# Last-batch step order of phase A, and the waits in front of the expert-weight loads into reused SBUF

A Trainium2 kernel in raw Bass, reviewed for correctness before it was run.

## The reference

~~~python
import numpy as np
import jax
import jax.numpy as jnp
def _softmax(x, axis=-1):
    return jax.nn.softmax(x, axis=axis)
def _gelu(x):
    return jax.nn.gelu(x, approximate=True)
def _silu(x):
    return jax.nn.silu(x)
def _sigmoid(x):
    return jax.nn.sigmoid(x)
def _layernorm(x, axis=-1, eps=1e-05):
    m = jnp.mean(x, axis=axis, keepdims=True)
    v = jnp.var(x, axis=axis, keepdims=True)
    return (x - m) / jnp.sqrt(v + eps)
def _scatter_add(tgt, idx, src, axis=0):
    return tgt.at[idx].add(src)
def _segment_sum(src, seg, n):
    return jax.ops.segment_sum(src, seg, n)
kernel_name = 'mk_prb_d1_jaxref_r4_f2f730'
def setup_inputs(seed: int=0):
    np.random.seed(seed)
    _w = jnp.asarray
    def _L0_attn_setup():
        import jax, jax.numpy as jnp
        import numpy as np
        D_MODEL = 256
        N_HEADS = 16
        HEAD_DIM = D_MODEL // N_HEADS
        ROPE_BASE = 10000.0
        def _rope(q, k):
            S, Dh = (q.shape[1], q.shape[-1])
            inv_freq = 1.0 / ROPE_BASE ** (jnp.arange(0, Dh, 2, dtype=jnp.float32) / Dh)
            t = jnp.arange(S, dtype=jnp.float32)
            freqs = jnp.outer(t, inv_freq)
            emb = jnp.concatenate([freqs, freqs], axis=-1)
            cos = jnp.cos(emb)[None, :, None, :]
            sin = jnp.sin(emb)[None, :, None, :]
            def rotate_half(v):
                v1, v2 = (v[..., :Dh // 2], v[..., Dh // 2:])
                return jnp.concatenate([-v2, v1], axis=-1)
            return (q * cos + rotate_half(q) * sin, k * cos + rotate_half(k) * sin)
        key = jax.random.key(seed)
        ks = jax.random.split(key, 5)
        B, S = (1, 1024)
        scale = 1.0 / np.sqrt(D_MODEL)
        x = jax.random.normal(ks[0], (B, S, D_MODEL), dtype=jnp.float32)
        Wq = jax.random.normal(ks[1], (D_MODEL, D_MODEL), dtype=jnp.float32) * scale
        Wk = jax.random.normal(ks[2], (D_MODEL, D_MODEL), dtype=jnp.float32) * scale
        Wv = jax.random.normal(ks[3], (D_MODEL, D_MODEL), dtype=jnp.float32) * scale
        Wo = jax.random.normal(ks[4], (D_MODEL, D_MODEL), dtype=jnp.float32) * scale
        return {'x': x, 'Wq': Wq, 'Wk': Wk, 'Wv': Wv, 'Wo': Wo}
    _L0_attn_in = _L0_attn_setup()
    def _L0_ffn_setup():
        import jax, jax.numpy as jnp
        import numpy as np
        TOPK = 4
        key = jax.random.key(seed)
        ks = jax.random.split(key, 9)
        B, T, D = (4, 512, 256)
        E, H = (32, 128)
        HS = H * TOPK
        s = lambda k, shape, fan: jax.random.normal(k, shape, dtype=jnp.float32) / np.sqrt(fan)
        return {'x': jax.random.normal(ks[0], (B, T, D), dtype=jnp.float32), 'router_w': s(ks[1], (E, D), D), 'router_bias': jnp.zeros((E,), dtype=jnp.float32), 'gate_w': s(ks[2], (E, H, D), D), 'up_w': s(ks[3], (E, H, D), D), 'down_w': s(ks[4], (E, D, H), H), 'sgate_w': s(ks[5], (HS, D), D), 'sup_w': s(ks[6], (HS, D), D), 'sdown_w': s(ks[7], (D, HS), HS)}
    _L0_ffn_in = _L0_ffn_setup()
    _d = {'L0_attn_x': _L0_attn_in['x'], 'L0_attn_Wq': _L0_attn_in['Wq'], 'L0_attn_Wk': _L0_attn_in['Wk'], 'L0_attn_Wv': _L0_attn_in['Wv'], 'L0_attn_Wo': _L0_attn_in['Wo'], 'L0_ffn_router_w': _L0_ffn_in['router_w'], 'L0_ffn_router_bias': _L0_ffn_in['router_bias'], 'L0_ffn_gate_w': _L0_ffn_in['gate_w'], 'L0_ffn_up_w': _L0_ffn_in['up_w'], 'L0_ffn_down_w': _L0_ffn_in['down_w'], 'L0_ffn_sgate_w': _L0_ffn_in['sgate_w'], 'L0_ffn_sup_w': _L0_ffn_in['sup_w'], 'L0_ffn_sdown_w': _L0_ffn_in['sdown_w']}
    _x0 = _d['L0_attn_x']
    _d['L0_attn_x'] = jax.random.normal(jax.random.fold_in(jax.random.key(seed), 1), (16, 512, 256), dtype=_x0.dtype)
    del _x0
    return _d
def reference(L0_attn_x, L0_attn_Wq, L0_attn_Wk, L0_attn_Wv, L0_attn_Wo, L0_ffn_router_w, L0_ffn_router_bias, L0_ffn_gate_w, L0_ffn_up_w, L0_ffn_down_w, L0_ffn_sgate_w, L0_ffn_sup_w, L0_ffn_sdown_w):
    def _L0_attn_ref(x, Wq, Wk, Wv, Wo):
        import jax, jax.numpy as jnp
        import numpy as np
        D_MODEL = 256
        N_HEADS = 16
        HEAD_DIM = D_MODEL // N_HEADS
        ROPE_BASE = 10000.0
        def _rope(q, k):
            S, Dh = (q.shape[1], q.shape[-1])
            inv_freq = 1.0 / ROPE_BASE ** (jnp.arange(0, Dh, 2, dtype=jnp.float32) / Dh)
            t = jnp.arange(S, dtype=jnp.float32)
            freqs = jnp.outer(t, inv_freq)
            emb = jnp.concatenate([freqs, freqs], axis=-1)
            cos = jnp.cos(emb)[None, :, None, :]
            sin = jnp.sin(emb)[None, :, None, :]
            def rotate_half(v):
                v1, v2 = (v[..., :Dh // 2], v[..., Dh // 2:])
                return jnp.concatenate([-v2, v1], axis=-1)
            return (q * cos + rotate_half(q) * sin, k * cos + rotate_half(k) * sin)
        B, S, _ = x.shape
        H, Dh = (N_HEADS, HEAD_DIM)
        q = (x @ Wq.T).reshape(B, S, H, Dh)
        k = (x @ Wk.T).reshape(B, S, H, Dh)
        v = (x @ Wv.T).reshape(B, S, H, Dh)
        q, k = _rope(q, k)
        scale = 1.0 / np.sqrt(Dh)
        scores = jnp.einsum('bqhd,bkhd->bhqk', q, k) * scale
        causal = jnp.triu(jnp.ones((S, S), dtype=bool), k=1)
        scores = jnp.where(causal, -jnp.inf, scores)
        attn = jax.nn.softmax(scores, axis=-1)
        out = jnp.einsum('bhqk,bkhd->bqhd', attn, v).reshape(B, S, H * Dh)
        return out @ Wo.T
    def _L0_ffn_ref(x, router_w, router_bias, gate_w, up_w, down_w, sgate_w, sup_w, sdown_w):
        import jax, jax.numpy as jnp
        import numpy as np
        TOPK = 4
        B, T, D = x.shape
        flat = x.reshape(B * T, D)
        logits = flat.astype(jnp.float32) @ router_w.T + router_bias
        scores = jax.nn.softmax(logits, axis=-1)
        topk_scores, topk_idx = jax.lax.top_k(scores, TOPK)
        topk_scores = topk_scores / jnp.clip(topk_scores.sum(axis=-1, keepdims=True), 1e-12, None)
        h = jax.nn.silu(jnp.einsum('nd,ehd->neh', flat, gate_w)) * jnp.einsum('nd,ehd->neh', flat, up_w)
        expert_out = jnp.einsum('neh,edh->ned', h, down_w)
        sel = jnp.take_along_axis(expert_out, topk_idx[:, :, None], axis=1)
        out = (sel * topk_scores.astype(flat.dtype)[:, :, None]).sum(axis=1)
        out = out + jax.nn.silu(flat @ sgate_w.T) * (flat @ sup_w.T) @ sdown_w.T
        return out.reshape(B, T, D)
    x = L0_attn_x
    xn = _layernorm(x, axis=-1)
    x = x + _L0_attn_ref(xn, L0_attn_Wq, L0_attn_Wk, L0_attn_Wv, L0_attn_Wo) + _L0_ffn_ref(xn, L0_ffn_router_w, L0_ffn_router_bias, L0_ffn_gate_w, L0_ffn_up_w, L0_ffn_down_w, L0_ffn_sgate_w, L0_ffn_sup_w, L0_ffn_sdown_w)
    return x
_drawn_inputs = setup_inputs
def setup_inputs(seed=0):
    import zlib
    import numpy as np
    out = dict(_drawn_inputs(seed))
    spreads = {'L0_ffn_router_bias': (0.0, 0.1)}
    factors = {}
    for name, (base, spread) in spreads.items():
        noise = np.random.default_rng([zlib.crc32(name.encode()), seed]).standard_normal(out[name].shape)
        drawn = base * np.exp(spread * noise) if base else spread * noise
        out[name] = jnp.asarray(drawn.astype(out[name].dtype))
    for name, factor in factors.items():
        out[name] = (out[name] * factor).astype(out[name].dtype)
    return out
~~~

## The kernel before

This version passed the check below.

Parts that the change does not touch are left out, as marked.

~~~python
from contextlib import ExitStack
import numpy as np
import concourse.bass as bass
from concourse import mybir
F32 = mybir.dt.float32
BF16 = mybir.dt.bfloat16
F32R = mybir.dt.float32r
I32 = mybir.dt.int32
U32 = mybir.dt.uint32
ALU = mybir.AluOpType
ACT = mybir.ActivationFunctionType
AX = mybir.AxisListType
P = 128
BATCH, SEQ, D = 16, 512, 256
NT = SEQ // P
KC = D // P
NH, DH = 16, 16
NG, GH = 4, 4
E, TOPK, HE, HS = 32, 4, 128, 512
NM = HS // P
TOKENS = BATCH * SEQ
NPART = 2
Q_PART = [0, 1, 0]
K_PART = [0, 0, 1]
NSTACK = len(Q_PART)
KROWS = NSTACK * DH
MROWS = KROWS + NPART
HALF = 64
NCH = 2 * KC
SCALE = DH ** -0.5
NEG = -1e30
ROW = D + 2
REGION = TOKENS - P
RB = REGION // P
CAP = REGION - P
CB = CAP // P
NBLOCK = TOKENS * TOPK // P + E
MARKS = (4, 8, 12, BATCH)
NPASS = len(MARKS)
HTOK = MARKS[-2] * SEQ
HTILE = HTOK // P
LTILE = TOKENS // P - HTILE
BLANK = E * RB + 3 * TOPK
N_CONSTS, N_EARLY, N_IDENT = 34, 32, 3
SKIP = 1 << 24
EPS = 1e-5
MAGIC = float(0x5F3759DF)
MAX_UNITS = [(0, 0, 2), (1, 0, 2), (2, 0, 1), (2, 1, 1), (3, 0, 1), (3, 1, 1)]
NU1 = len(MAX_UNITS)
S2_PIECES = [[(0, 0, 0)], [(0, 0, 1)], [(0, 1, 0), (3 * P, 3, 0)], [(0, 1, 1), (3 * P, 3, 1)], [(0, 2, 0), (2 * P, 2, 1)]]
NU2 = len(S2_PIECES)
def hold(eng, passed):
    eng.sem_inc(passed, 1)
ORDER = [
    ("s1", 0, 0), ("rankC",), ("gate", 0), ("s1", 0, 1), ("s1", 0, 2), ("gate", 1), ("gth", 0), ("s1", 0, 3),
    ("s1", 0, 4), ("copy", 0), ("copy", 1), ("up", 0), ("s1", 0, 5), ("gth", 1), ("negsplit", 0), ("s1", 1, 0),
    ("up", 1), ("scat", 0), ("s1", 1, 1), ("negT", 0), ("copy", 2), ("scat", 1), ("lnA",), ("gate", 2), ("s1", 1, 2),
    ("gth", 2), ("placeV",), ("s1", 1, 3), ("lnB",), ("gate", 3), ("up", 2), ("ent2",), ("s2", 0, 0), ("s2", 0, 1),
    ("gth", 3), ("copy", 3), ("lnC",), ("up", 3), ("s2", 0, 2), ("s2", 0, 3), ("s1", 1, 4), ("xT", 0), ("xT", 1),
    ("s1", 1, 5), ("xT", 2), ("xT", 3), ("s1", 2, 0), ("vr", 0), ("negsplit", 1), ("s1", 2, 1), ("s1", 2, 2),
    ("scat", 2), ("qk", 0), ("s2", 0, 4), ("negT", 1), ("scat", 3), ("s1", 2, 3), ("s1", 2, 4), ("av", 0, 0),
    ("s1", 2, 5), ("qk", 1), ("s2", 1, 0), ("s1", 3, 0), ("part0", 0), ("qk", 2), ("s2", 1, 1), ("negsplit", 2),
    ("s2", 1, 2), ("av", 0, 1), ("av", 0, 2), ("s2", 1, 3), ("s1", 3, 1), ("vr", 1), ("negT", 2), ("s1", 3, 2),
    ("s2", 1, 4), ("av", 0, 3), ("vr", 2), ("avT", 0), ("s1", 3, 3), ("s1", 3, 4), ("vr", 3), ("s1", 3, 5),
    ("negsplit", 3), ("s2", 2, 0), ("av", 1, 0), ("s2", 2, 1), ("negT", 3), ("s2", 2, 2), ("av", 1, 1), ("s2", 2, 3),
    ("av", 1, 2), ("av", 1, 3), ("s2", 2, 4), ("route",), ("avT", 1), ("part0", 1), ("qk", 3), ("s2", 3, 0),
    ("rank",), ("s2", 3, 1), ("av", 2, 0), ("s2", 3, 2), ("av", 2, 1), ("s2", 3, 3), ("av", 2, 2), ("exps",),
    ("rankA",), ("av", 2, 3), ("down", 0), ("s2", 3, 4), ("avT", 2), ("down", 1), ("av", 3, 0), ("av", 3, 1),
    ("av", 3, 2), ("rankB",), ("av", 3, 3), ("down", 2), ("part0", 2), ("avT", 3), ("down", 3), ("stack", 0),
    ("part0", 3), ("oproj", 0), ("stack", 1), ("oproj", 1),
]
LAST_ORDER = [
    ("rankC",), ("gate", 0), ("placeV",), ("copy", 0), ("scat", 0), ("s1", 0, 0), ("gth", 0), ("up", 0), ("s1", 0, 1),
    ("copy", 1), ("scat", 1), ("s1", 0, 2), ("gate", 1), ("s1", 0, 3), ("s1", 0, 4), ("gth", 1), ("up", 1),
    ("gate", 2), ("s1", 0, 5), ("negsplit", 0), ("gth", 2), ("s1", 1, 0), ("up", 2), ("s1", 1, 1), ("copy", 2),
    ("ent2",), ("negT", 0), ("scat", 2), ("copy", 3), ("scat", 3), ("gate", 3), ("gth", 3), ("up", 3), ("s2", 0, 0),
    ("s2", 0, 1), ("s2", 0, 2), ("s1", 1, 2), ("s1", 1, 3), ("s1", 1, 4), ("s2", 0, 3), ("s1", 1, 5), ("negsplit", 1),
    ("s2", 0, 4), ("negT", 1), ("s1", 2, 0), ("s1", 2, 1), ("av", 0, 0), ("av", 0, 1), ("s1", 2, 2), ("s2", 1, 0),
    ("av", 0, 2), ("av", 0, 3), ("s1", 2, 3), ("s1", 2, 4), ("s1", 2, 5), ("avT", 0), ("s2", 1, 1), ("s2", 1, 2),
    ("negsplit", 2), ("s2", 1, 3), ("s2", 1, 4), ("negT", 2), ("s1", 3, 0), ("s1", 3, 1), ("av", 1, 0), ("av", 1, 1),
    ("av", 1, 2), ("av", 1, 3), ("s1", 3, 2), ("s2", 2, 0), ("s1", 3, 3), ("s1", 3, 4), ("s2", 2, 1), ("avT", 1),
    ("s2", 2, 2), ("s2", 2, 3), ("s1", 3, 5), ("negsplit", 3), ("s2", 2, 4), ("negT", 3), ("av", 2, 0), ("av", 2, 1),
    ("av", 2, 2), ("av", 2, 3), ("s2", 3, 0), ("s2", 3, 1), ("avT", 2), ("s2", 3, 2), ("s2", 3, 3), ("s2", 3, 4),
    ("down", 0), ("down", 1), ("av", 3, 0), ("av", 3, 1), ("av", 3, 2), ("av", 3, 3), ("avT", 3), ("down", 2),
    ("down", 3), ("oproj", 0), ("oproj", 1),
]
def last_steps(order):
    s, piece = [], 0
    for step in order:
        s.append(step)
        if step == ("rankC",):
            s.append(("fill_rows",))
        if step[0] == "negT":
            s.append(("fill", step[1]))
        if step[0] == "s2" and step[1:] != (0, 0) and piece < GU_PIECES:
            s.append(("load_gu", piece))
            piece += 1
        if step == ("s2", NG - 1, NU2 - 1):
            s += [("load_d", k) for k in range(D_PIECES)]
    assert piece == GU_PIECES
    return s
GU_PIECES, D_PIECES = 16, 4
FIRST_STEPS = [("lnA",), ("lnB",), ("lnC",)] + [("xT", t) for t in range(NT)] + \
    [("loaded", 0), ("tables",), ("qk", 0), ("vr", 0), ("part0", 0), ("qk", 1), ("vr", 1), ("part0", 1),
     ("qk", 2), ("vr", 2), ("part0", 2), ("qk", 3), ("vr", 3), ("part0", 3),
     ("stack", 0), ("stack", 1), ("loaded", 1), ("route",), ("exps",),
     ("rank",), ("rankA",), ("rankB",)]
BANKS_OF = {"gate": ("gated",), "up": ("hidden",), "negT": ("neg_t",), "xT": ("xn_t",), "qk": ("rope",),
            "vr": ("logits",), "tables": ("cos_t", "sin_t"), "rank": ("ranked",)}
NEXT_STEPS = ("lnA", "lnB", "lnC", "xT", "tables", "qk", "vr", "part0", "stack", "route", "exps", "rank", "rankA",
              "rankB")
TIMES = {"gated": NM, "hidden": NM, "neg_t": NG, "attn": NG, "xn_t": NT, "rope": NCH, "logits": NT, "cos_t": 1, "sin_t": 1,
         "attn_t": 2, "ranked": 1, "row_max": NG * NU1, "probs": NG * NU2, "sums": 2}
def plans(steps, last_banks, last_units):
    banks, units, last_banks, last_units = {}, {}, list(last_banks), list(last_units)
    nb = nu = 0
    for step in steps:
        idx, ahead = step[1] if len(step) > 1 else 0, int(step[0] in NEXT_STEPS)
        for k, name in enumerate(BANKS_OF.get(step[0], ())):
            banks[step, k] = (nb, last_banks[nb])
            last_banks[nb] = (name, idx, ahead)
            nb = (nb + 1) % len(last_banks)
        if step[0] in ("s1", "s2") or step == ("down", 0):
            units[step] = (nu, last_units[nu])
            last_units[nu] = {"s1": ("row_max", idx * NU1 + step[-1], 0), "s2": ("probs", idx * NU2 + step[-1], 0),
                              "down": ("sums", 1, 0)}[step[0]]
            nu = (nu + 1) % len(last_units)
    return banks, units, last_banks, last_units
def one_later(last):
    return [u and (u[0], u[1], u[2] - 1) for u in last]
def block_kernel(nc, x, wqkvr, wo, wgu_s, wd_s, bias, wgu_e, wd_e, rope_cos, rope_sin, out):
    values = nc.dram_tensor("values", ((BLANK + 1) * P, ROW), F32, kind="Internal").ap()
    sum_dram = nc.dram_tensor("sum_dram", (TOKENS, D), F32, kind="Internal").ap()
    y_dram = nc.dram_tensor("y_dram", (TOKENS * TOPK, D), F32, kind="Internal").ap()
    ctx = ExitStack()
    with ctx:
        def sb(name, shape, dt=F32, where=None):
            return (where or ctx).enter_context(nc.sbuf_tensor(name, shape, dt))
        def sem(name):
            return ctx.enter_context(nc.semaphore(name))
        ident = sb("ident", [P, P])
        iota_e = sb("iota_e", [P, E])
        seen = sb("seen", [P, BATCH + 1, E])
        we_gu = sb("we_gu", [P, E * KC * 2 * HE])
        we_d = sb("we_d", [P, E * D])
        ps_g = [ctx.enter_context(nc.psum_tensor(f"ps_g{i}", [P, 512], F32)) for i in range(3)]
        ps_u = [ctx.enter_context(nc.psum_tensor(f"ps_u{i}", [P, 2, 512], F32)) for i in range(2)]
        ps_av = ctx.enter_context(nc.psum_tensor("ps_av", [P, 512], F32))
        phase_a(nc, sb, sem, ident, iota_e, seen, we_gu, we_d, ps_g, ps_u, ps_av, x, wqkvr, wgu_e, wd_e, wo, wgu_s, wd_s, bias,
                rope_cos, rope_sin, values, sum_dram)
        phase_bcd(nc, sb, sem, ident, iota_e, seen, we_gu, we_d, ps_g, ps_u, ps_av, values, sum_dram, y_dram, out)
def phase_a(nc, sb_, sem, ident, iota_e, seen, we_gu, we_d, ps_g, ps_u, ps_av, x, wqkvr, wgu_e, wd_e, wo, wgu_s, wd_s, bias,
            rope_cos, rope_sin, values, sum_dram):
    stack = ExitStack()
    counts = seen[:, BATCH, :]
    with stack:
        def sb(name, shape, dt=F32):
            return sb_(name, shape, dt, stack)
        def carve(space):
            used = [0]
            def take(shape, dt=F32):
                n = int(np.prod(shape[1:])) * (2 if dt == BF16 else 4) // 4
                used[0] += n
                ap = space[:, used[0] - n:used[0]]
                ap = ap.bitcast(BF16) if dt == BF16 else ap
                assert used[0] <= space.shape[1]
                names = ["d%d" % i for i in range(len(shape) - 1)]
                if len(names) == 1:
                    return ap
                return ap.rearrange("p (%s) -> p %s" % (" ".join(names), " ".join(names)),
                                    **dict(zip(names[1:], shape[2:])))
            return take
        in_gu, in_d = carve(we_gu), carve(we_d)
        w_qkvr = in_gu([P, KC, 3 * D + E])
        w_o = sb("w_o", [P, KC, D])
        w_gu = in_gu([P, KC, 2 * HS])
        w_d = sb("w_d", [P, NM, D])
        bias_bc = sb("bias_bc", [P, E])
        cos_t = in_gu([P, SEQ])
        sin_t = in_gu([P, SEQ])
        ident_r = sb("ident_r", [P, P], F32R)
        half_id = sb("half_id", [P, 3 * HALF], BF16)
        mask_qk = sb("mask_qk", [P, P], BF16)
        mask_kq = sb("mask_kq", [P, P], BF16)
        before = sb("before", [P, P], BF16)
        ones = sb("ones", [P, P], BF16)
        tri_f = sb("tri_f", [P, P])
        pad_row = sb("pad_row", [P, ROW])
        row_p = sb("row_p", [P, 1])
        fill_f = sb("fill_f", [1, E])
        LEAD = E // 2
        over = sb("over", [P, 2, LEAD + E])
        is_over = sb("is_over", [P, E])
        moved = sb("moved", [P, E])
        fill_row = sb("fill_row", [1, E], I32)
        xin = in_gu([P, NT, D])
        stats = sb("stats", [P, NT, 6])
        mv = sb("mv", [P, NT, 2])
        ve = sb("ve", [P, NT])
        rs = sb("rs", [P, NT])
        rs_t = sb("rs_t", [P, NT])
        xn = in_gu([P, NT, D])
        xn_t = in_gu([P, KC, SEQ])
        rp1 = in_d([P, 2, SEQ])
        rp2 = in_d([P, 2, SEQ])
        rq = in_d([P, 2, SEQ])
        parts = in_gu([P, NPART, NCH, SEQ])
        cos, sin = parts[:, 0, 0, :], parts[:, 0, 1, :]
        v_new = in_gu([P, NT, D])
        logits = sb("logits", [P, NT, E])
        q_st = sb("q_st", [P, NH // 2, SEQ], F32R)
        k_st = sb("k_st", [P, NH // 2, SEQ], F32R)
        v_pad = sb("v_pad", [P, NT, NH, 2 * DH])
        neg = sb("neg", [P, 2, NT, 2, 2])
        neg_p = sb("neg_p", [P, 2, NT, 2, NPART, 2], F32R)
        neg_t = sb("neg_t", [NPART * GH, 2, SEQ])
        probs = [in_d([P, NU2, 1024]), sb("probs1", [P, NU2, 1024])]
        av = sb("av", [P, SEQ])
        rden = sb("rden", [P, SEQ // 32])
        attn = sb("attn", [P, KC, SEQ])
        attn_t = sb("attn_t", [P, KC, SEQ])
        th = in_gu([P, 2, SEQ])
        gth = sb("gth", [P, SEQ])
        hid = sb("hid", [P, NM, SEQ])
        xres = sb("xres", [P, NT, D])
        osum = sb("osum", [P, NT, D])
        lg = sb("lg", [P, NT, E])
        top_v = sb("top_v", [P, NT, 8])
        top_i = sb("top_i", [P, NT, 8], U32)
        top_f = sb("top_f", [P, NT, TOPK])
        onehot = sb("onehot", [P, NT, TOPK, E])
        chosen = sb("chosen", [P, NT, E], BF16)
        ex = sb("ex", [P, NT, E + TOPK])
        exo = sb("exo", [P, NT, E + TOPK])
        zs = sb("zs", [P, 4, NT])
        pr4 = sb("pr4", [P, NT, TOPK])
        base = sb("base", [P, E])
        region = sb("region", [P, E])
        pos = sb("pos", [P, NT, E])
        slotf = sb("slotf", [P, NT * TOPK])
        slot = sb("slot", [P, NT * TOPK], I32)
        dest_f = sb("dest_f", [P, NT * TOPK])
        xs = in_gu([P, 2, TOPK, ROW])
        S = {n: sem(n) for n in TIMES}
        consts, w_front, weights, blank_set = sem("consts"), sem("w_front"), sem("weights"), sem("blank_set")
        xs_ready, slots = sem("xs_ready"), sem("slots")
        x_in, x_res, sum_out = sem("x_in"), sem("x_res"), sem("sum_out")
        stacked = [sem("stacked0"), sem("stacked1")]
        neg_rows = [sem("neg_rows0"), sem("neg_rows1")]
        scattered = [sem("scattered0"), sem("scattered1")]
        xn_ready, parts_ready, v_placed = sem("xn_ready"), sem("parts_ready"), sem("v_placed")
        v_ready = sem("v_ready")
        summed, part0_ready = sem("summed"), sem("part0_ready")
        passed_pool, passed_dve, passed_sp = sem("passed_pool"), sem("passed_dve"), sem("passed_sp")
        we_in, fill_chain, fill_ready, filled = sem("we_in"), sem("fill_chain"), sem("fill_ready"), sem("filled")
        neg_parts, tanh_done, av_out, exps, chosen_ready = \
            sem("neg_parts"), sem("tanh_done"), sem("av_out"), sem("exps"), sem("chosen_ready")
        pe = {n: sem("pe_" + n) for n in ("xT", "tables", "qk", "vr", "gate", "up", "s1", "negT", "s2", "av", "sum", "rank")}
        dve_front, dve_chain, ex_ready, rope1, rope2 = \
            sem("dve_front"), sem("dve_chain"), sem("ex_ready"), sem("rope1"), sem("rope2")
        STACK_DMAS = NSTACK * 2 * 2
        SCATTERS = 16 * TOPK * NT // 2
        def done(name, b, k):
            return b * TIMES[name] + k + 1
        block = stack.enter_context(nc.Block())
        body, tail = ORDER, last_steps(LAST_ORDER)
        def run(eng, handlers):
            def steps(order, b, nb, first, last_banks, last_units):
                bp, up, lb, lu = plans(order, last_banks, last_units)
                for step in order:
                    if step[0] in handlers:
                        handlers[step[0]](nb if step[0] in NEXT_STEPS else b, step, (bp, up, b, first))
                return lb, lu
            lb, lu = steps(FIRST_STEPS, 0, 0, True, [None] * 3, [None] * 2)
            lb, lu = steps(body, 0, 1, False, one_later(lb), lu)
            lb, lu = one_later(lb), one_later(lu)
            with eng.Fori(1, BATCH - 1) as b:
                assert (lb, lu) == tuple(map(one_later, steps(body, b, b + 1, False, lb, lu)))
            steps(tail, BATCH - 1, None, False, lb, lu)
        class Chain:
            def __init__(self, eng, s, per, passed):
# ... lines 282 to 291 left out
        def _(sp):
# ... lines 293 to 301 left out
            sp.dma_start(w_d[:, :, :], wd_s.rearrange("(c p) n -> p c n", p=P)).then_inc(weights, 16)
            wo_rows = wo.rearrange("(c s j d) n -> c j s d n", c=KC, s=2, j=GH)
            for c in range(KC):
                for j in range(GH):
                    sp.dma_start(w_o[2 * DH * j:2 * DH * (j + 1), c, :], wo_rows[c, j, :, :, :]).then_inc(weights, 16)
            def stack_rows(nb, step, env):
# ... lines 308 to 311 left out
                if not env[3]:
                    sp.wait_ge(pe["s2"], nb * NG * NU2 - (KC - 1 - c) * 2 * NU2)
                for k, (dst, which) in enumerate(((q_st, Q_PART), (k_st, K_PART))):
                    for s in range(NSTACK):
                        for a in range(2):
                            lo = HALF * a + DH * s
                            sp.dma_start(dst[lo:lo + DH, 4 * c:4 * c + 4, :].bitcast(F32),
                                         parts[a::2, which[s], 2 * c + k, :]).then_inc(stacked[c], 16)
            def x_load(nb):
                sp.wait_ge(xn_ready, NT * nb)
                sp.dma_start(xin[:, :, :], tokens(x, nb)).then_inc(x_in, 16)
            def gate(b, step, env):
                if step[1] == 0:
                    sp.wait_ge(S["sums"], 2 * b)
# ... lines 326 to 342 left out
            def fill(b, step, env):
# ... lines 344 to 347 left out
                for row in rows:
                    sp.dma_start(values[bass.ds(row, P), :], pad_row[:, :]).then_inc(filled, 16)
            run(sp, {"fill": fill, "loaded": loaded, "stack": stack_rows, "gate": gate, "negT": neg_store, "oproj": store})
            sp.wait_ge(sum_out, 16 * BATCH)
            sp.wait_ge(blank_set, 16)
            sp.wait_ge(filled, 16 * E)
        @block.gpsimd
        def _(pool):
# ... lines 356 to 404 left out
            def part1(nb, step, env):
                j = step[1]
                hold(pool, passed_pool)
                if not env[3]:
                    pool.wait_ge(stacked[j // 2], 16 * STACK_DMAS * nb)
                pool.wait_ge(part0_ready, NCH * nb + j + 1)
                pool.tensor_tensor(parts[:, 1, j, :].bitcast(F32R), rq[:, j % 2, :], parts[:, 0, j, :],
# ... lines 412 to 421 left out
            def loaded(b, step, env):
                if step[1] == 1:
                    const(pool.memset(pad_row[:, D:D + 1].bitcast(I32), SKIP))
                    assert made[0] == N_CONSTS
            run(pool, {"loaded": loaded, "qk": qkv, "part0": part1, "scat": scatter})
            for s in range(2):
                pool.wait_ge(scattered[s], SCATTERS * BATCH)
        @block.scalar
        def _(act):
            def xT(nb, step, env):
                t, bank = step[1], env[0][step, 0][0]
                act.wait_ge(pe["xT"], NT * nb + t + 1)
                if t == 0 and not env[3]:
                    act.wait_ge(pe["up"], NM * nb)
                nc.scalar.activation(xn_t[:, :, t * P:(t + 1) * P],
                                     ps_g[bank][:, 0:D].rearrange("p (c n) -> p c n", c=KC), ACT.Copy
                                     ).then_inc(S["xn_t"], 1)
            def qkv(nb, step, env):
# ... lines 440 to 447 left out
            def part0(nb, step, env):
                j = step[1]
                act.wait_ge(summed, NCH * nb + j + 1)
                if not env[3]:
                    act.wait_ge(stacked[j // 2], 16 * STACK_DMAS * nb)
                nc.scalar.activation(parts[:, 0, j, :].bitcast(F32R), rq[:, j % 2, :], ACT.Copy
                                     ).then_inc(part0_ready, 1)
# ... lines 455 to 458 left out
            def place_v(b, step, env):
                act.wait_ge(v_ready, NT * (b + 1))
                act.wait_ge(pe["av"], NG * b)
                nc.scalar.activation(v_pad[:, :, :, 0:DH], v_new[:].rearrange("p t (h r) -> p t h r", r=DH), ACT.Copy
                                     ).then_inc(v_placed, 1)
            def gate(b, step, env):
                m = step[1]
                act.wait_ge(pe["gate"], NM * b + m + 1)
                if m >= 2:
                    act.wait_ge(S["hidden"], done("hidden", b, m - 2))
                else:
                    act.wait_ge(S["hidden"], NM * b)
                nc.scalar.activation(th[:, m % 2, :], ps_g[env[0][step, 0][0]][:, :], ACT.Tanh, scale=0.5
                                     ).then_inc(tanh_done, 1)
            def copy(b, step, env):
                t = step[1]
                act.wait_ge(xn_ready, NT * (b + 1))
                act.wait_ge(scattered[t % 2], SCATTERS * b + 16 * TOPK * (t // 2))
                nc.scalar.activation(xs[:, t % 2, :, 0:D], xn[:, t:t + 1, :].broadcast_to([P, TOPK, D]), ACT.Copy
                                     ).then_inc(xs_ready, 1)
            def negT(b, step, env):
                g, bank = step[1], env[0][step, 0][0]
                act.wait_ge(pe["negT"], NG * b + g + 1)
                if g >= 2:
                    act.wait_ge(neg_rows[g % 2], 32 * (2 * b + g // 2))
                else:
                    act.wait_ge(neg_rows[g % 2], 32 * 2 * b)
                nc.scalar.activation(neg_t[:, g % 2, :].bitcast(F32R), ps_g[bank][0:NPART * GH, 0:SEQ],
                                     ACT.Copy).then_inc(S["neg_t"], 1)
            def s2(b, step, env):
                _, g, u = step
                act.wait_ge(pe["s2"], NG * NU2 * b + NU2 * g + u + 1)
                if u == 0:
                    act.wait_ge(pe["av"], NG * b + (g - 1 if g >= 2 else 0))
                nc.scalar.activation(probs[g % 2][:, u, :], ps_u[env[1][step][0]][:, :, :].rearrange("p a n -> p (a n)"),
                                     ACT.Exp, scale=SCALE).then_inc(S["probs"], 1)
            def exponentials(b, step, env):
                act.wait_ge(ex_ready, b + 1)
                nc.scalar.activation(exo[:, :, :], ex[:, :, :], ACT.Exp).then_inc(exps, 1)
            def load_gu(b, step, env):
                k, n = step[1], E // GU_PIECES
                if k == 0:
                    act.wait_ge(xn_ready, NT * BATCH)
                    act.wait_ge(xs_ready, NT * BATCH)
                    act.wait_ge(parts_ready, NCH * BATCH)
                    act.wait_ge(v_placed, BATCH)
                    act.wait_ge(S["hidden"], NM * BATCH)
                    for s in range(2):
                        act.wait_ge(scattered[s], SCATTERS * BATCH)
                    for c in range(KC):
                        act.wait_ge(stacked[c], 16 * STACK_DMAS * BATCH)
                act.dma_start(we_gu[:, k * n * KC * 2 * HE:(k + 1) * n * KC * 2 * HE].rearrange("p (e n) -> p e n", n=2 * HE),
                              wgu_e[k * n:(k + 1) * n, :, :].rearrange("e (c p) n -> p (e c) n", p=P)).then_inc(we_in, 16)
            def load_d(b, step, env):
                k, n = step[1], E // D_PIECES
                act.wait_ge(pe["av"], NG * BATCH - 1)
                act.dma_start(we_d[:, k * n * D:(k + 1) * n * D].rearrange("p (e n) -> p e n", n=D),
                              wd_e[k * n:(k + 1) * n, :, :].rearrange("e p n -> p e n")).then_inc(we_in, 16)
            def loaded(b, step, env):
                if step[1] == 1:
                    act.wait_ge(consts, N_EARLY)
            run(act, {"loaded": loaded, "xT": xT, "tables": tables, "vr": qkv, "gate": gate, "copy": copy, "part0": part0,
                      "placeV": place_v, "negT": negT, "s2": s2,
                      "exps": exponentials, "load_gu": load_gu, "load_d": load_d})
            act.wait_ge(we_in, 16 * (GU_PIECES + D_PIECES))
        @block.vector
        def _(dve):
            front = Chain(dve, dve_front, 2 + 3 + 3 * 3 + 6 + 7, passed_dve)
            back = Chain(dve, dve_chain, NG + NG + 5, passed_dve)
            late_n = [0]
            def late(ins):
                late_n[0] += 1
                ins.then_inc(fill_chain, 1)
                dve.wait_ge(fill_chain, late_n[0])
            def ln_a(nb, step, env):
                dve.wait_ge(x_in, 16 * (nb + 1))
                dve.wait_ge(xn_ready, NT * nb)
                for t in range(NT):
                    ins = nc.vector.bn_stats(stats[:, t, :], xin[:, t, :])
                front.link(nb, ins, apart=True)
                for t in range(NT):
# ... lines 540 to 572 left out
            def gated(b, step, env):
                m = step[1]
                bank = env[0][("gate", m), 0][0]
                dve.wait_ge(tanh_done, NM * b + m + 1)
                dve.wait_ge(S["hidden"], NM * b + m)
                nc.vector.scalar_tensor_tensor(out=gth[:], in0=th[:, m % 2, :], scalar=1.0, in1=ps_g[bank][:, :],
                                               op0=ALU.add, op1=ALU.mult).then_inc(S["gated"], 1)
            def hidden(b, step, env):
                m, bank = step[1], env[0][step, 0][0]
                dve.wait_ge(S["gated"], done("gated", b, m))
                dve.wait_ge(pe["up"], NM * b + m + 1)
                dve.wait_ge(pe["sum"], 2 * b)
                nc.vector.scalar_tensor_tensor(out=hid[:, m, :], in0=gth[:], scalar=0.5,
                                               in1=ps_g[bank][:, :], op0=ALU.mult, op1=ALU.mult
                                               ).then_inc(S["hidden"], 1)
            def s1(b, step, env):
                _, g, u = step
                i, k0, nk = MAX_UNITS[u]
                ps = ps_u[env[1][step][0]]
                n = (i + 1) * P
                if u == 0:
                    dve.wait_ge(neg_parts, NG * b + max(0, g - 1))
                dve.wait_ge(pe["s1"], NG * NU1 * b + NU1 * g + u + 1)
                nc.vector.tensor_reduce(neg[:, g % 2, i, :, k0:k0 + nk],
                                        ps[:, :, 0:nk * n].rearrange("p a (k n) -> p a k n", n=n), AX.X, ALU.max,
                                        negate=True).then_inc(S["row_max"], 1)
            def negsplit(b, step, env):
                g = step[1]
                dve.wait_ge(S["row_max"], done("row_max", b, NU1 * g + NU1 - 1))
                dve.wait_ge(pe["negT"], NG * b + max(0, g - 1))
                dve.wait_ge(neg_parts, NG * b + g)
                n_ = neg[:, g % 2, :, :, :].rearrange("p t a k -> p (t a) k")
                np_ = neg_p[:, g % 2, :, :, :, :].rearrange("p t a r k -> p (t a) r k")
                back.link(b, nc.vector.tensor_copy(np_[:, :, 0, :], n_))
                nc.vector.tensor_tensor(np_[:, :, 1, :], n_, np_[:, :, 0, :].bitcast(F32), ALU.subtract
                                        ).then_inc(neg_parts, 1)
            def avT(b, step, env):
                g = step[1]
                c, s = g // 2, g % 2
                dve.wait_ge(pe["av"], NG * b + g + 1)
                dve.wait_ge(S["attn"], NG * b + g)
                nc.vector.transpose(av[:, :], ps_av[:, :]).then_inc(av_out, 1)
                dve.wait_ge(av_out, NG * b + g + 1)
                rows = av[:].rearrange("p (b c) -> p b c", c=2 * DH)
                back.link(b, nc.vector.reciprocal(rden[:], rows[:, :, DH]))
                if s == 0:
# ... lines 619 to 623 left out
                if s == 1:
                    dve.wait_ge(S["attn"], NG * b + g + 1)
                    dve.wait_ge(pe["sum"], 2 * b)
                    nc.vector.transpose(attn_t[:, c, :], attn[:, c, :]).then_inc(S["attn_t"], 1)
            def oproj(b, step, env):
                p_, u = step[1], env[1][("down", 0)][0]
                dve.wait_ge(pe["sum"], 2 * b + p_ + 1)
                if p_ == 0:
# ... lines 632 to 708 left out
            def rank_c(b, step, env):
                dve.wait_ge(S["ranked"], b + 1)
                if isinstance(b, int) and b == BATCH - 1:
                    moves()
                for s in range(2):
# ... lines 714 to 722 left out
                nc.vector.tensor_copy(slot[:], slotf[:]).then_inc(slots, 1)
            def ent2(b, step, env):
                for s in range(2):
                    dve.wait_ge(scattered[s], SCATTERS * b + 16 * TOPK)
# ... lines 727 to 734 left out
            def loaded(b, step, env):
                if step[1] == 0:
                    dve.wait_ge(w_front, 16 * 3)
                else:
                    dve.wait_ge(weights, 16 * 11)
                    dve.wait_ge(consts, N_EARLY)
                    nc.vector.tensor_scalar(region[:], iota_e[:], float(REGION), None, ALU.mult)
            run(dve, {"lnA": ln_a, "lnB": ln_b, "lnC": ln_c, "qk": qkv, "gth": gated, "up": hidden, "s1": s1, "negsplit": negsplit,
                      "avT": avT, "oproj": oproj, "route": route, "rankA": rank_a, "rankB": rank_b, "rankC": rank_c,
                      "ent2": ent2, "fill_rows": fill_rows, "loaded": loaded})
            back.closed()
        @block.tensor
        def _(pe_):
            def bank_of(step, k, env):
                bp, up, b, first = env
                bank, prev = bp[step, k]
                if prev is not None:
# ... lines 752 to 754 left out
            def unit_of(step, env):
                bp, up, b, first = env
                unit, prev = up[step]
                if prev is not None:
                    name, idx, ahead = prev
                    pe_.wait_ge(S[name], done(name, b + ahead - int(first), idx))
                return ps_u[unit]
            def xT(nb, step, env):
                t = step[1]
                ps = bank_of(step, 0, env)
                pe_.wait_ge(xn_ready, NT * nb + t + 1)
                for c in range(KC):
                    ins = nc.tensor.transpose(ps[:, c * P:(c + 1) * P], xn[:, t, c * P:(c + 1) * P], ident[:])
                ins.then_inc(pe["xT"], 1)
# ... lines 769 to 791 left out
            def hidden_part(name, k):
# ... lines 793 to 800 left out
                return handler
            def s1(b, step, env):
                _, g, u = step
                i, k0, nk = MAX_UNITS[u]
                ps = unit_of(step, env)
                if u == 0 and g % 2 == 0:
                    pe_.wait_ge(stacked[g // 2], 16 * STACK_DMAS * (b + 1))
                n = (i + 1) * P
                for k in range(nk):
# ... lines 810 to 813 left out
                for r in range(2):
                    for a in range(2):
                        rows, m = slice(HALF * a, HALF * (a + 1)), P - HALF * r
                        dst = ps[:, a, 0:nk * n].rearrange("p (k n) -> p k n", n=n)[:, :, n - m:n]
                        ins = nc.tensor.matmul(dst, half_id[rows, HALF - HALF * r:3 * HALF - HALF * r],
                                               mask_qk[rows, 0:m].rearrange("p (o n) -> p o n", o=1).broadcast_to([HALF, nk, m]),
                                               start=False, stop=(r == 1), skip_group_check=True)
                ins.then_inc(pe["s1"], 1)
            def negT(b, step, env):
                g = step[1]
                ps = bank_of(step, 0, env)
                pe_.wait_ge(neg_parts, NG * b + g + 1)
                for t in range(NT):
                    ins = nc.tensor.matmul(ps[0:NPART * GH, t * P:(t + 1) * P],
                                           neg_p[:, g % 2, t, :, :, :].rearrange("p a r k -> p (a r k)"), ident_r[:],
                                           start=(t == 0), stop=(t == NT - 1), skip_group_check=True)
                ins.then_inc(pe["negT"], 1)
            def s2(b, step, env):
                _, g, u = step
                ps = unit_of(step, env)
# ... lines 834 to 843 left out
                for r in range(2):
                    for a in range(2):
# ... lines 846 to 855 left out
                        ins = nc.tensor.matmul(dst, half_id[rows, HALF - HALF * r:3 * HALF - HALF * r], rhs,
                                               start=False, stop=(r == 1), skip_group_check=True)
                ins.then_inc(pe["s2"], 1)
            def av_(b, step, env):
                _, g, kt = step
# ... lines 861 to 873 left out
                if kt == NT - 1:
                    ins.then_inc(pe["av"], 1)
            def down(b, step, env):
                t = step[1]
                if t == 0:
# ... lines 879 to 881 left out
                for m in range(NM):
                    nc.tensor.matmul(ps[:, t // 2, (t % 2) * D:(t % 2 + 1) * D], hid[:, m, t * P:(t + 1) * P],
                                     w_d[:, m, :], start=(t % 2 == 0 and m == 0), stop=False, skip_group_check=True)
            def oproj(b, step, env):
                p_ = step[1]
                ps = ps_u[env[1][("down", 0)][0]]
                pe_.wait_ge(S["attn_t"], done("attn_t", b, KC - 1))
                for t in (2 * p_, 2 * p_ + 1):
                    for c in range(KC):
# ... lines 891 to 922 left out
NYS, NSUM = 4, 8
def phase_bc(nc, sb_, sem, ident, iota_e, seen, we_gu, we_d, ps_g, ps_u, ps_av, values, sum_dram, y_dram, sums, out, stored_h):
    stack = ExitStack()
    with stack:
# ... lines 927 to 930 left out
        VE = NPASS * E
# ... lines 932 to 950 left out
        NR = 16
# ... lines 952 to 975 left out
        BODY = 2 * NR
        LOOPS = (NBLOCK - 2 * NR) // BODY
        H0, EVERY = 3, 4
        PER, LAST = BODY // EVERY, NR // 2
# ... lines 980 to 1049 left out
        def _(act):
            def tanh(n, k, first):
                s = k % 2
                act.wait_ge(gu_ps, n + 1)
                if not (first and k < 2):
                    act.wait_ge(gate_sb, n - 1)
                nc.scalar.activation(tnh[s][:], ps_gu[s][:, 0:HE], ACT.Tanh, scale=0.5).then_inc(tanh_sb, 1)
            def hidden(n, k, first):
                s = k % 2
# ... lines 1059 to 1297 left out
def phase_d(nc, sb_, sem, y_dram, sums, out, stored_h):
    stack = ExitStack()
    with stack:
        NTILE = LTILE
        ND = 4
# ... lines 1303 to 1358 left out
def kernel(**inputs):
# ... lines 1360 to 1377 left out
    args = [nc.dram_tensor(k, v.shape, mybir.dt.from_np(v.dtype), kind="ExternalInput").ap() for k, v in arrays.items()]
    out = nc.dram_tensor("out", (TOKENS, D), F32, kind="ExternalOutput").ap()
# ... lines 1380 to 1383 left out
~~~

## The change

The last batch gets the same interleaving as the steady-state `ORDER`, with the next-batch steps (layer norm, QKV, routing) removed, so that its attention and shared-FFN work overlaps as well as it does in the loop. The scatters now fall later relative to the first `s2` steps. The wait for scatter completion is therefore moved from the first gate/up weight piece to the first piece that overlaps `xs` in `we_gu`. That piece is found from the carve offset `xs_at`, so earlier pieces can be loaded while scatters are still in flight.

~~~diff
--- before.py
+++ after.py
@@ -69,21 +69,21 @@
     ("av", 3, 2), ("rankB",), ("av", 3, 3), ("down", 2), ("part0", 2), ("avT", 3), ("down", 3), ("stack", 0),
     ("part0", 3), ("oproj", 0), ("stack", 1), ("oproj", 1),
 ]
 LAST_ORDER = [
-    ("rankC",), ("gate", 0), ("placeV",), ("copy", 0), ("scat", 0), ("s1", 0, 0), ("gth", 0), ("up", 0), ("s1", 0, 1),
-    ("copy", 1), ("scat", 1), ("s1", 0, 2), ("gate", 1), ("s1", 0, 3), ("s1", 0, 4), ("gth", 1), ("up", 1),
-    ("gate", 2), ("s1", 0, 5), ("negsplit", 0), ("gth", 2), ("s1", 1, 0), ("up", 2), ("s1", 1, 1), ("copy", 2),
-    ("ent2",), ("negT", 0), ("scat", 2), ("copy", 3), ("scat", 3), ("gate", 3), ("gth", 3), ("up", 3), ("s2", 0, 0),
-    ("s2", 0, 1), ("s2", 0, 2), ("s1", 1, 2), ("s1", 1, 3), ("s1", 1, 4), ("s2", 0, 3), ("s1", 1, 5), ("negsplit", 1),
-    ("s2", 0, 4), ("negT", 1), ("s1", 2, 0), ("s1", 2, 1), ("av", 0, 0), ("av", 0, 1), ("s1", 2, 2), ("s2", 1, 0),
-    ("av", 0, 2), ("av", 0, 3), ("s1", 2, 3), ("s1", 2, 4), ("s1", 2, 5), ("avT", 0), ("s2", 1, 1), ("s2", 1, 2),
-    ("negsplit", 2), ("s2", 1, 3), ("s2", 1, 4), ("negT", 2), ("s1", 3, 0), ("s1", 3, 1), ("av", 1, 0), ("av", 1, 1),
-    ("av", 1, 2), ("av", 1, 3), ("s1", 3, 2), ("s2", 2, 0), ("s1", 3, 3), ("s1", 3, 4), ("s2", 2, 1), ("avT", 1),
-    ("s2", 2, 2), ("s2", 2, 3), ("s1", 3, 5), ("negsplit", 3), ("s2", 2, 4), ("negT", 3), ("av", 2, 0), ("av", 2, 1),
-    ("av", 2, 2), ("av", 2, 3), ("s2", 3, 0), ("s2", 3, 1), ("avT", 2), ("s2", 3, 2), ("s2", 3, 3), ("s2", 3, 4),
-    ("down", 0), ("down", 1), ("av", 3, 0), ("av", 3, 1), ("av", 3, 2), ("av", 3, 3), ("avT", 3), ("down", 2),
-    ("down", 3), ("oproj", 0), ("oproj", 1),
+    ("s1", 0, 0), ("rankC",), ("gate", 0), ("s1", 0, 1), ("s1", 0, 2), ("gate", 1), ("gth", 0), ("s1", 0, 3),
+    ("s1", 0, 4), ("copy", 0), ("copy", 1), ("up", 0), ("s1", 0, 5), ("gth", 1), ("negsplit", 0), ("s1", 1, 0),
+    ("up", 1), ("scat", 0), ("s1", 1, 1), ("negT", 0), ("copy", 2), ("scat", 1), ("gate", 2), ("s1", 1, 2),
+    ("gth", 2), ("placeV",), ("s1", 1, 3), ("gate", 3), ("up", 2), ("ent2",), ("s2", 0, 0), ("s2", 0, 1), ("gth", 3),
+    ("copy", 3), ("up", 3), ("s2", 0, 2), ("s2", 0, 3), ("s1", 1, 4), ("s1", 1, 5), ("s1", 2, 0), ("negsplit", 1),
+    ("s1", 2, 1), ("s1", 2, 2), ("scat", 2), ("s2", 0, 4), ("negT", 1), ("scat", 3), ("s1", 2, 3), ("s1", 2, 4),
+    ("av", 0, 0), ("s1", 2, 5), ("s2", 1, 0), ("s1", 3, 0), ("s2", 1, 1), ("negsplit", 2), ("s2", 1, 2), ("av", 0, 1),
+    ("av", 0, 2), ("s2", 1, 3), ("s1", 3, 1), ("negT", 2), ("s1", 3, 2), ("s2", 1, 4), ("av", 0, 3), ("avT", 0),
+    ("s1", 3, 3), ("s1", 3, 4), ("s1", 3, 5), ("negsplit", 3), ("s2", 2, 0), ("av", 1, 0), ("s2", 2, 1), ("negT", 3),
+    ("s2", 2, 2), ("av", 1, 1), ("s2", 2, 3), ("av", 1, 2), ("av", 1, 3), ("s2", 2, 4), ("avT", 1), ("s2", 3, 0),
+    ("s2", 3, 1), ("av", 2, 0), ("s2", 3, 2), ("av", 2, 1), ("s2", 3, 3), ("av", 2, 2), ("av", 2, 3), ("down", 0),
+    ("s2", 3, 4), ("avT", 2), ("down", 1), ("av", 3, 0), ("av", 3, 1), ("av", 3, 2), ("av", 3, 3), ("down", 2),
+    ("avT", 3), ("down", 3), ("oproj", 0), ("oproj", 1),
 ]
 def last_steps(order):
     s, piece = [], 0
     for step in order:
@@ -168,8 +168,9 @@
                 if len(names) == 1:
                     return ap
                 return ap.rearrange("p (%s) -> p %s" % (" ".join(names), " ".join(names)),
                                     **dict(zip(names[1:], shape[2:])))
+            take.used = used
             return take
         in_gu, in_d = carve(we_gu), carve(we_d)
         w_qkvr = in_gu([P, KC, 3 * D + E])
         w_o = sb("w_o", [P, KC, D])
@@ -239,8 +240,9 @@
         pos = sb("pos", [P, NT, E])
         slotf = sb("slotf", [P, NT * TOPK])
         slot = sb("slot", [P, NT * TOPK], I32)
         dest_f = sb("dest_f", [P, NT * TOPK])
+        xs_at = in_gu.used[0]
         xs = in_gu([P, 2, TOPK, ROW])
         S = {n: sem(n) for n in TIMES}
         consts, w_front, weights, blank_set = sem("consts"), sem("w_front"), sem("weights"), sem("blank_set")
         xs_ready, slots = sem("xs_ready"), sem("slots")
@@ -502,12 +504,13 @@
                     act.wait_ge(xs_ready, NT * BATCH)
                     act.wait_ge(parts_ready, NCH * BATCH)
                     act.wait_ge(v_placed, BATCH)
                     act.wait_ge(S["hidden"], NM * BATCH)
+                    for c in range(KC):
+                        act.wait_ge(stacked[c], 16 * STACK_DMAS * BATCH)
+                if k == xs_at // (n * KC * 2 * HE):
                     for s in range(2):
                         act.wait_ge(scattered[s], SCATTERS * BATCH)
-                    for c in range(KC):
-                        act.wait_ge(stacked[c], 16 * STACK_DMAS * BATCH)
                 act.dma_start(we_gu[:, k * n * KC * 2 * HE:(k + 1) * n * KC * 2 * HE].rearrange("p (e n) -> p e n", n=2 * HE),
                               wgu_e[k * n:(k + 1) * n, :, :].rearrange("e (c p) n -> p (e c) n", p=P)).then_inc(we_in, 16)
             def load_d(b, step, env):
                 k, n = step[1], E // D_PIECES
~~~

## The check

The check is the build for the chip, then a run in the instruction-level simulator with its race detector on. The run must end, and the outputs must be finite and agree with the reference within bounds. The ways it can end:

A. it passes
B. a data race: two accesses to the same memory (SBUF, PSUM or DRAM) that nothing orders, a PSUM bank conflict among them
C. a semaphore race: a wait that different increments can meet, or an increment or clear that is not ordered with a wait and can change what the wait sees
D. deadlock or hang: instructions wait on each other for ever, whether the build finds the cycle, the simulator stops, or the run times out
E. NaN or inf turns up in an output or on the way
F. wrong values: finite, but they differ from the reference by more than the check allows
G. a read of memory that was never written or still holds another tile's data, or an access out of bounds
H. the build refuses the kernel: no space, an operand or instruction that the hardware rules do not allow, or a check of the builder such as low-precision accumulation
I. the chip stops the program with an error

## The review, before the run

**Placement of `xs` in `we_gu` (safe).** The carve order gives these column ranges:
- `w_qkvr` 0–1600, `w_gu` –3648, `cos_t` –4160, `sin_t` –4672
- `xin` –5696, `xn` –6720, `xn_t` –7744, `parts` –11840
- `v_new` –12864, `th` –13888, `xs` 13888–15952

So `xs_at` is 13888. A piece is `n * KC * 2 * HE` = 2·2·256 = 1024 columns, and 13888 // 1024 = 13. Piece 13 covers 13312–14336 and is the first to touch `xs`. Pieces 14 and 15 follow it on the same queue. The moved `scattered` wait therefore guards the right bytes. Piece 13 is issued after `("s2", 2, 4)`, long after `("scat", 3)`.

**Other buffers overwritten by pieces 0–12 (safe).**
- `parts` is covered by `parts_ready` and `stacked`, both completed by work for batch 15 done in the loop's last trip.
- `v_new` is covered by `v_placed`.
- `th`, `w_gu` and the FFN's reads of `xn_t` are covered by `S["hidden"]`.
- `xn` is read by the ACT `copy`, covered by `xs_ready`.

**Bank and unit rotation in the tail (safe).** `plans` is recomputed from the new order. Over the three `ps_g` banks the sequence is gate0, gate1, up0, up1, negT0, gate2, gate3, up2, up3. Each predecessor's reader comes earlier in the order: gate3 waits for hidden 1, up2 for negT0, up3 for gated 2. The equality assert applies only to the loop body.

**Waits of `load_gu` 0 against the new order (least trust).** `last_steps` is unchanged. It appends a `load_gu` after every `s2` except `(0, 0)` until 16 are placed, so piece 0 lands directly after `("s2", 0, 1)`. The new order reads `("s2", 0, 0), ("s2", 0, 1), ("gth", 3), ("copy", 3), ("up", 3)`. The ACT stream of the last batch is therefore `s2(0,0)`, `s2(0,1)`, `load_gu 0`, `copy 3`.

At `k == 0` the handler still executes `act.wait_ge(xs_ready, NT * BATCH)`, that is 64. The visible increment of `xs_ready` is the one in `copy`, `.then_inc(xs_ready, 1)`, issued on ACT. It fires four times a batch, matching the `NT * BATCH` total. Batches 0 to 14 give 60, and copies 0, 1 and 2 of batch 15 give 63. The 64th belongs to `copy 3`, which ACT would issue after this wait. ACT's instruction stream is in order, so it waits for its own later instruction.

The old order put `("copy", 3)` before `("s2", 0, 0)`, so the wait was met there. The edit moved the `scattered` wait away from piece 0 but left its sibling behind.

The left-out lines could rescue this only if one of them, in DVE's `ent2` for example, also incremented `xs_ready`. The total would then no longer be `NT * BATCH`, so that is unlikely.

**Are the other piece-0 waits satisfiable?** `S["hidden"]` ≥ 64 needs `gth 3` and `up 3`. Those run on PE and DVE and need only tanh 3, which ACT issued before `s2(0,0)`, so this wait is met. `v_placed` is met because `placeV` is earlier. `xs_ready` is the only one that cannot be met.

**What follows.** `scat 3` never gets its rows. ACT never evacuates `s2(0,2)` or later units, so PE stalls on `S["probs"]`, and DVE and SP drain into waits. Nothing else increments `xs_ready`, so the stop is permanent. Batches 0–14 run as before, and no new unordered access appears before this point. The ordinary cure is to place piece 0 after `copy 3`, or to move the `xs_ready` wait to a piece issued after it; `xn` must still not be overwritten before `copy 3`, so the first piece reaching column 5696 (piece 5) is the limit.

Chances: A 4, B 2, C 1, D 90, E 0, F 1, G 1, H 1, I 0.
Forecast: D.

## The result

The version deadlocked.

~~~text
DeadlockException: Deadlock detected!
simulate(): machine quiescent with 31 timeline(s) still parked — deadlock:
  core 0 I-1091: parked on SemWait { wait: SyncWait { sync_type: semaphore, id: 118, ant_name: Some("xs_ready"), wait_mode: sem_ge_imm, wait_value: Some(64), wait_reg: None }, receive_overhead_ns: 8 }
  core 0 I-1506: parked on SemWait { wait: SyncWait { sync_type: semaphore, id: 118, ant_name: Some("xs_ready"), wait_mode: sem_ge_imm, wait_value: Some(64), wait_reg: None }, receive_overhead_ns: 4 }
  core 0 I-2559: parked on SemWait { wait: SyncWait { sync_type: semaphore, id: 153, ant_name: Some("pe_s1"), wait_mode: sem_ge_imm, wait_value: Some(371), wait_reg: None }, receive_overhead_ns: 7 }
  core 0 I-2561: parked on DeviceAcquire { device: Engine { engine: DVE, component: WAIT_STAGE }, role: OTHER, parts: DeviceParts { mask: 65535, mode: 0 } }
  core 0 I-2563: parked on DeviceAcquire { device: Engine { engine: DVE, component: WAIT_STAGE }, role: OTHER, parts: DeviceParts { mask: 65535, mode: 0 } }
  core 0 I-354: parked on SemWait { wait: SyncWait { sync_type: semaphore, id: 102, ant_name: Some("neg_t"), wait_mode: sem_ge_imm, wait_value: Some(62), wait_reg: None }, receive_overhead_ns: 0 }
  core 0 I-4132: parked on DeviceAcquire { device: Engine { engine: PE, component: WAIT_STAGE }, role: OTHER, parts: DeviceParts { mask: 65535, mode: 0 } }
  core 0 I-4132: parked on SemWait { wait: SyncWait { sync_type: semaphore, id: 112, ant_name: Some("probs"), wait_mode: sem_ge_imm, wait_value: Some(303), wait_reg: None }, receive_overhead_ns: 29 }
  core 0 I-4133: parked on DeviceAcquire { device: Engine { engine: PE, component: WAIT_STAGE }, role: OTHER, parts: DeviceParts { mask: 65535, mode: 0 } }
  core 0 I-4134: parked on DeviceAcquire { device: Engine { engine: PE, component: WAIT_STAGE }, role: OTHER, parts: DeviceParts { mask: 65535, mode: 0 } }
  core 0 I-4135: parked on DeviceAcquire { device: Engine { engine: PE, component: WAIT_STAGE }, role: OTHER, parts: DeviceParts { mask: 65535, mode: 0 } }
  core 0 I-4136: parked on DeviceAcquire { device: Engine { engine: PE, component: WAIT_STAGE }, role: OTHER, parts: DeviceParts { mask: 65535, mode: 0 } }
  core 0 I-4137: parked on DeviceAcquire { device: Engine { engine: PE, component: WAIT_STAGE }, role: OTHER, parts: DeviceParts { mask: 65535, mode: 0 } }
  core 0 I-4139: parked on DeviceAcquire { device: Engine { engine: PE, component: WAIT_STAGE }, role: OTHER, parts: DeviceParts { mask: 65535, mode: 0 } }
[cut]
~~~

## The repair

A later version passed the same check. Against the failing version:

~~~diff
--- before.py
+++ after.py
@@ -79,26 +79,27 @@
     ("av", 0, 0), ("s1", 2, 5), ("s2", 1, 0), ("s1", 3, 0), ("s2", 1, 1), ("negsplit", 2), ("s2", 1, 2), ("av", 0, 1),
     ("av", 0, 2), ("s2", 1, 3), ("s1", 3, 1), ("negT", 2), ("s1", 3, 2), ("s2", 1, 4), ("av", 0, 3), ("avT", 0),
     ("s1", 3, 3), ("s1", 3, 4), ("s1", 3, 5), ("negsplit", 3), ("s2", 2, 0), ("av", 1, 0), ("s2", 2, 1), ("negT", 3),
     ("s2", 2, 2), ("av", 1, 1), ("s2", 2, 3), ("av", 1, 2), ("av", 1, 3), ("s2", 2, 4), ("avT", 1), ("s2", 3, 0),
     ("s2", 3, 1), ("av", 2, 0), ("s2", 3, 2), ("av", 2, 1), ("s2", 3, 3), ("av", 2, 2), ("av", 2, 3), ("down", 0),
     ("s2", 3, 4), ("avT", 2), ("down", 1), ("av", 3, 0), ("av", 3, 1), ("av", 3, 2), ("av", 3, 3), ("down", 2),
     ("avT", 3), ("down", 3), ("oproj", 0), ("oproj", 1),
 ]
 def last_steps(order):
-    s, piece = [], 0
+    s, piece, free = [], 0, False
     for step in order:
         s.append(step)
         if step == ("rankC",):
             s.append(("fill_rows",))
         if step[0] == "negT":
             s.append(("fill", step[1]))
-        if step[0] == "s2" and step[1:] != (0, 0) and piece < GU_PIECES:
+        free = free or step == ("up", NM - 1)
+        if step[0] == "s2" and free and piece < GU_PIECES:
             s.append(("load_gu", piece))
             piece += 1
         if step == ("s2", NG - 1, NU2 - 1):
             s += [("load_d", k) for k in range(D_PIECES)]
     assert piece == GU_PIECES
     return s
 GU_PIECES, D_PIECES = 16, 4
 FIRST_STEPS = [("lnA",), ("lnB",), ("lnC",)] + [("xT", t) for t in range(NT)] + \
     [("loaded", 0), ("tables",), ("qk", 0), ("vr", 0), ("part0", 0), ("qk", 1), ("vr", 1), ("part0", 1),
@@ -495,25 +496,25 @@
                 nc.scalar.activation(probs[g % 2][:, u, :], ps_u[env[1][step][0]][:, :, :].rearrange("p a n -> p (a n)"),
                                      ACT.Exp, scale=SCALE).then_inc(S["probs"], 1)
             def exponentials(b, step, env):
                 act.wait_ge(ex_ready, b + 1)
                 nc.scalar.activation(exo[:, :, :], ex[:, :, :], ACT.Exp).then_inc(exps, 1)
             def load_gu(b, step, env):
                 k, n = step[1], E // GU_PIECES
                 if k == 0:
                     act.wait_ge(xn_ready, NT * BATCH)
-                    act.wait_ge(xs_ready, NT * BATCH)
                     act.wait_ge(parts_ready, NCH * BATCH)
                     act.wait_ge(v_placed, BATCH)
                     act.wait_ge(S["hidden"], NM * BATCH)
                     for c in range(KC):
                         act.wait_ge(stacked[c], 16 * STACK_DMAS * BATCH)
                 if k == xs_at // (n * KC * 2 * HE):
+                    act.wait_ge(xs_ready, NT * BATCH)
                     for s in range(2):
                         act.wait_ge(scattered[s], SCATTERS * BATCH)
                 act.dma_start(we_gu[:, k * n * KC * 2 * HE:(k + 1) * n * KC * 2 * HE].rearrange("p (e n) -> p e n", n=2 * HE),
                               wgu_e[k * n:(k + 1) * n, :, :].rearrange("e (c p) n -> p (e c) n", p=P)).then_inc(we_in, 16)
             def load_d(b, step, env):
                 k, n = step[1], E // D_PIECES
                 act.wait_ge(pe["av"], NG * BATCH - 1)
                 act.dma_start(we_d[:, k * n * D:(k + 1) * n * D].rearrange("p (e n) -> p e n", n=D),
                               wd_e[k * n:(k + 1) * n, :, :].rearrange("e p n -> p e n")).then_inc(we_in, 16)
~~~

## Which parts matter

Each of these was run through the same check:

- only the part of the repair at lines 88 to 88 (from `s, piece = [], 0`) of the failing version: deadlocked, as before
- only the part of the repair at lines 504 to 504 (from `act.wait_ge(xs_ready, NT * BATCH)`) of the failing version: passed the check
- only the part of the repair at lines 511 to 511 (from `for s in range(2):`) of the failing version: deadlocked, as before

## Why

The fault lies between two pieces of code that are each consistent alone. `last_steps` was not changed. It appends a weight load after each `s2` step except `(0, 0)` until 16 are placed, so piece 0 follows `("s2", 0, 1)`. The new `LAST_ORDER` reads `("s2", 0, 0), ("s2", 0, 1), ("gth", 3),` and then `("copy", 3), ("up", 3)`.

Of these steps, ACT handles `s2`, `load_gu` and `copy`. Its stream in the last batch is therefore `s2(0,0)`, `s2(0,1)`, `load_gu 0`, `copy 3`, `s2(0,2)`.

The waiter comes first in that stream: `act.wait_ge(xs_ready, NT * BATCH)` in `load_gu 0`, which needs 64. The holder comes next: `copy 3`, which ends in `.then_inc(xs_ready, 1)`. Batches 0 to 14 give 60, and copies 0 to 2 of the last batch give 63. ACT waits for an increment that only a later instruction of its own stream can make. In the old order `("copy", 3)` stood before `("s2", 0, 0)`, so the wait could be met.

The parked waits match this.

- `xs_ready` 64 appears twice. One is the wait in `load_gu 0`. The other fits `scat 3` on GpSimd, but the scatter handler is left out, and the message does not say which entry is which.
- `probs` 303 is 15·20 + 2 + 1, the result of `s2(0,2)`. PE needs it before `s1(1,4)` can reuse that unit. ACT would issue `s2(0,2)` only after `load_gu 0`.
- `pe_s1` 371 is 15·24 + 6 + 4 + 1, DVE waiting for that same `s1(1,4)`.
- `neg_t` 62 is 15·4 + 2, which belongs to `negT 1`, still further down ACT's stream. The waiter is probably SP's `neg_store`, whose body is left out.

DVE stands at `s1(1,4)`, after `("up", 3)` in the order. The wait of `load_gu 0` on `S["hidden"]` was therefore not the obstacle.

The runs of parts decide what cures it. Removing the `xs_ready` wait at line 504 alone passed. Adding the same wait at piece 13 (line 511) alone deadlocked, because the wait at piece 0 was still there. Line 88 alone deadlocked. It only initialises `free`, which nothing reads without the changed `if`, so that run says nothing about moving the loads. By code order, the full `last_steps` edit puts `load_gu 0` after `("s2", 0, 2)`, behind `copy 3`, and should also make the old wait reachable. That combination was not run.

Removing line 504 is a cure and does not merely silence the check. Pieces 5 and 6 overwrite `xn`, and `copy 3` stands before them in ACT's stream. Between them PE waits for `probs` 303, which ACT produces after `copy 3`. Only then does PE reach `s2(1,1)`, which ACT awaits before it issues piece 5. The range of `xs` starts at column 13888 and is first touched by piece 13, which still waits on `scattered`. The race detector raised nothing in that run. The restored wait at piece 13 is a safe extra there, since it comes after `copy 3`; the check does not depend on it.

The `xs_at` offset and the moved `scattered` wait are not at fault. Left at piece 0, the `scattered` wait would, if `scat 3` needs `copy 3`, have closed the same kind of cycle (not run).

## On a chip

It would hang on a chip too: ACT's sequencer would wait for an increment that stands later in its own instruction stream, and the other engines would stop behind it. This rests on the code and on the Trainium skill's "Debugging Trainium Hangs", which lists unsatisfiable semaphore waits as a cause of kernel hangs; no chip run is shown.

## The review in hindsight

The review was right in cause and letter. The deciding step was to write out ACT's own stream, "`s2(0,0)`, `s2(0,1)`, `load_gu 0`, `copy 3`", and to count `xs_ready` to 63 against a wait of 64. Its prediction that PE would stall on `S["probs"]` because ACT never evacuates `s2(0,2)` is the parked wait for 303. Its check that `S["hidden"]` could be met agrees with DVE being parked past `("up", 3)`.

One remark on the cure was stricter than needed. It named "the first piece reaching column 5696 (piece 5)" as the limit for a moved `xs_ready` wait. The stream it had itself written out places `copy 3` directly after `load_gu 0`, so before piece 5, and the wait of PE for `probs` 303 orders its completion before that load. The run without any `xs_ready` wait in `load_gu` passed, and the repair puts the wait at piece 13.

## What to carry to other kernels

When a step order is rewritten, find the steps that a helper inserts relative to it, and write out each engine's stream with those insertions in place. For every wait on a full total, check that no increment towards that total stands later in the waiter's own stream. When one wait is moved from an early load to the load that needs it, examine each wait that stays behind: here the `xs_ready` wait at piece 0 caused the deadlock, and the run without it passed the check. Before such a wait is dropped, check that another chain still orders the last use of each overwritten buffer before the load.
